# A change to a kernel

A Trainium2 kernel in raw Bass. Each change is traced through the code before it is run; then its result is given, and at the end why.

## The inputs

From the reference program:

~~~python
kernel_name = 'mk_gnn_resnorm_d2_gnn_r8_3ecc0a'
~~~

The reference program's inputs, by name, type and shape:

~~~text
x: float32 [6250, 128]
src: int32 [206250]
dst: int32 [206250]
edge_attr_128: float32 [206250, 128]
edge_attr_16: float32 [206250, 16]
edge_weight1: float32 [206250, 1]
L0_gnn_W_lin: float32 [128, 128]
L0_gnn_W_edge: float32 [128, 16]
L0_gnn_att_src: float32 [1, 4, 32]
L0_gnn_att_dst: float32 [1, 4, 32]
L0_gnn_att_edge: float32 [1, 4, 32]
L0_gnn_bias: float32 [128]
L0_gnn_ln_gamma: float32 [128]
L0_gnn_ln_beta: float32 [128]
L1_gnn_Wq: float32 [128, 128]
L1_gnn_Wk: float32 [128, 128]
L1_gnn_Wv: float32 [128, 128]
~~~

## The kernel

This version passes the check below. Parts that the changes do not touch are left out, as marked.

~~~python
import numpy as np
import concourse.bass as bass
from concourse import mybir
F32 = mybir.dt.float32
BF16 = mybir.dt.bfloat16
I32 = mybir.dt.int32
ALU = mybir.AluOpType
ACT = mybir.ActivationFunctionType
AX = mybir.AxisListType
P = 128
NODES, FEAT = 6250, 128
EDGES = 206250
HEADS0, HEADS1 = 4, 8
EDGE_DIM = 16
GROUP = 8
CHUNK_GROUPS = 12
CHUNK_TILES = GROUP * CHUNK_GROUPS
RUNS = P // HEADS0
RUN = CHUNK_TILES * P // RUNS
RUN_TILES = RUN // P
TILES = -(-EDGES // P)
CHUNKS = -(-TILES // CHUNK_TILES)
TILES0 = CHUNKS * CHUNK_TILES
GROUPS0 = TILES0 // GROUP
GROUPS1 = -(-TILES // GROUP)
LAST_TILES = TILES - (CHUNKS - 1) * CHUNK_TILES
LAST_GROUPS = -(-LAST_TILES // GROUP)
NODE_BLOCKS = -(-(NODES + P) // P)
NODE_ROWS = NODE_BLOCKS * P
XROW = FEAT + HEADS0
PARTS = 3
BATCH = 5
BATCHES = NODE_BLOCKS // BATCH
RING_COLS = 2 * CHUNK_TILES * XROW
LN_EPS = 1e-5
SLOPE = 0.2
NEG = -1e30
assert GROUP * EDGE_DIM == P and CHUNKS % 2 == 1 and BATCHES % 2 == 0
assert RUN_TILES * RUNS == CHUNK_TILES and LAST_GROUPS % 2 == 0
def counter(eng, name):
    reg = eng.alloc_register(name)
    eng.reg_mov(reg, 0)
    return reg
def window_starts(eng, regs, base_row, first_group, pass_no):
    eng.reg_load(regs, base_row[0:1, bass.DynSlice(first_group, len(regs))])
    out = []
    for reg in regs:
        eng.reg_add(reg, reg, pass_no * P)
        eng.reg_alu(reg, reg, NODES, op=ALU.min)
        out.append(eng.snap(reg, min_val=0, max_val=NODES))
    return out
def wait_here(eng, sem, value, gate):
    eng.wait_ge(sem, value)
    eng.sem_inc(gate, 1)
def program(nc, xT, xpad, src_idx0, src_idx1, dst_tile, dst_row, dst_runs, base_rep, last_rep, base_row,
            ea_turned, ea, ew, w_linT, w_lin, att, w_edge, att_edge, wqkvT, rows, ident, iota, node_of, own_tile, sel, sel_parts, fold,
            out):
    S = nc.alloc_semaphore
    def sb(name, shape, dt=F32):
        return nc.alloc_sbuf_tensor(name, shape, dt).ap()
    x_table = nc.dram_tensor("x_table", [NODE_ROWS, XROW], F32, kind="Internal").ap()
    ai_table = nc.dram_tensor("ai_table", [NODE_ROWS, 3 * HEADS0], BF16, kind="Internal").ap()
    q_table = nc.dram_tensor("q_table", [NODE_ROWS, FEAT], F32, kind="Internal").ap()
    kv_table = nc.dram_tensor("kv_table", [NODE_ROWS, 2 * FEAT], F32, kind="Internal").ap()
    ident_sb = sb("ident_sb", [P, P])
    iota_sb = sb("iota_sb", [P, P])
    iota_pass = sb("iota_pass", [P, P])
    sel_sb = sb("sel_sb", [P, P])
    fold_sb = sb("fold_sb", [PARTS * HEADS0, HEADS0])
    sel_parts_sb = sb("sel_parts_sb", [P, PARTS * HEADS0])
    drel = sb("drel", [P, TILES0])
    base_sb = sb("base_sb", [1, GROUPS0], I32)
    passes_sb = sb("passes_sb", [P, 1], I32)
    sumT = sb("sumT", [P, NODE_ROWS])
    denT = sb("denT", [PARTS * HEADS0, NODE_ROWS])
    we_att = sb("we_att", [P, GROUP * HEADS0])
    base_f = sb("base_f", [P, GROUPS0])
    node_col = sb("node_col", [P, 1])
    node_pass = sb("node_pass", [P, 1])
    ring = sb("ring", [P, RING_COLS])
    x1_rows = ring[:, RING_COLS - NODE_ROWS:]
    work = sb("work", [P, 5 * GROUP * P])
    idx0 = [sb(f"idx{i}", [P, CHUNK_TILES], I32) for i in range(2)]
    idx0_in = [S(f"idx_in{i}") for i in range(2)]
    psum = nc.alloc_psum_tensor("psum", [P, 8 * 512], F32).ap()
    bank = [psum[:, i * 512:(i + 1) * 512] for i in range(4)]
    wide = [psum[:, (4 + 2 * i) * 512:(6 + 2 * i) * 512] for i in range(2)]
    dst_i = ring[:, 0:TILES0].bitcast(I32)
    base_i = ring[:, TILES0:TILES0 + GROUPS0].bitcast(I32)
    last_i = ring[:, TILES0 + GROUPS0:TILES0 + 2 * GROUPS0].bitcast(I32)
    span_i = ring[:, TILES0 + 2 * GROUPS0:TILES0 + 3 * GROUPS0].bitcast(I32)
    at = TILES0 + 3 * GROUPS0
    att_sb = ring[:, at:at + 2 * HEADS0]
    w_lin_sb = ring[:, at + 16:at + 16 + FEAT]
    w_edge_sb = ring[:, at + 160:at + 160 + P]
    att_edge_sb = ring[:, at + 288:at + 288 + HEADS0]
    own_tile_sb = ring[:, at + 292:at + 292 + GROUP * HEADS0]
    at += 384
    W0 = FEAT + 2 * HEADS0
    rhs0 = ring[:, at:at + W0]
    at += W0
    xT_sb = ring[:, at:at + NODE_ROWS]
    at += NODE_ROWS
    table_rows = ring[:, at:at + NODE_BLOCKS * XROW].rearrange("p (b w) -> p b w", w=XROW)
    at += NODE_BLOCKS * XROW
    AI = NODE_BLOCKS * HEADS0
    ai_all = ring[:, at:at + AI]
    ai_rest = ring[:, at + AI:at + 2 * AI]
    ai_parts = ring[:, at + 2 * AI:at + 4 * AI].bitcast(BF16)[:, 0:3 * AI].rearrange("p (b s h) -> p b s h", s=3, h=HEADS0)
    ai_made = S("ai_made")
    ai_split = S("ai_split")
    ai_out = S("ai_out")
    consts_in = S("consts_in")
    ints_in = S("ints_in")
    weights_in = S("weights_in")
    folded = S("folded")
    folded_sb = S("folded_sb")
    xT_in = [S(f"xT_in{i}") for i in range(3)]
    rows_made = S("rows_made")
    rows_copied = S("rows_copied")
    rows_out = S("rows_out")
    PIECE_PAIRS = 5
# ... lines 123 to 125 left out
    assert PIECES * PIECE_NODES == NODE_ROWS and at + 4 * AI <= RING_COLS
    pair_ps = [psum[:, (2 + j) * 512:(2 + j) * 512 + 2 * W0] for j in range(PIECE_PAIRS)]
    with nc.Block() as block:
        @block.sync
        def _(sp):
# ... lines 131 to 136 left out
            with sp.Fori(0, PIECES) as i:
                sp.wait_ge(rows_copied, PIECE_PAIRS * (i + 2))
                sp.dma_start(x_table[bass.DynSlice(i * PIECE_NODES, PIECE_NODES), :].rearrange("(b p) w -> p b w", p=P),
                             table_rows[:, bass.DynSlice(i * 2 * PIECE_PAIRS, 2 * PIECE_PAIRS), :]).then_inc(rows_out, 16)
# ... lines 141 to 146 left out
        def _(pool):
# ... lines 148 to 151 left out
            pool.dma_start(idx0[0], src_idx0[0, :, :]).then_inc(idx0_in[0], 16)
# ... lines 153 to 173 left out
        def _(act):
            act.sem_inc(rows_copied, PIECE_PAIRS)
# ... lines 176 to 178 left out
                    act.activation(table_rows[:, (i * PIECE_PAIRS + j) * 2:(i * PIECE_PAIRS + j) * 2 + 2, :],
                                   pair_ps[j].rearrange("p (b w) -> p b w", b=2)[:, :, 0:XROW], ACT.Copy)\
                        .then_inc(rows_copied, 1)
        @block.vector
        def _(dve):
            dve.sem_inc(ai_made, PIECE_PAIRS)
            dve.memset(sumT, 0.0)
            dve.wait_ge(weights_in, 96)
            dve.wait_ge(folded, 1)
            dve.tensor_copy(rhs0[:, FEAT:W0], bank[0][:, 0:2 * HEADS0]).then_inc(folded_sb, 1)
            dve.tensor_tensor(out=we_att.rearrange("p (t h) -> p t h", h=HEADS0),
                              in0=bank[1][:, 0:HEADS0].unsqueeze(1).to_broadcast([P, GROUP, HEADS0]),
                              in1=own_tile_sb.rearrange("p (t h) -> p t h", h=HEADS0), op=ALU.mult)
            with dve.Fori(0, PIECES) as i:
                for j in range(PIECE_PAIRS):
                    dve.wait_ge(rows_copied, PIECE_PAIRS * (i + 1) + j + 1)
                    dve.tensor_copy(ai_all[:, bass.DynSlice((i * PIECE_PAIRS + j) * 2 * HEADS0, 2 * HEADS0)]
                                    .rearrange("p (b h) -> p b h", b=2),
                                    pair_ps[j].rearrange("p (b w) -> p b w", b=2)[:, :, XROW:W0]).then_inc(ai_made, 1)
            per_block = lambda t: t.rearrange("p (b h) -> p b h", h=HEADS0)
            dve.drain()
            dve.tensor_copy(ai_parts[:, :, 0, :], per_block(ai_all))
            for part in range(1, PARTS):
                dve.drain()
                dve.tensor_tensor(out=per_block(ai_rest if part == 1 else ai_all),
                                  in0=per_block(ai_all if part == 1 else ai_rest),
                                  in1=ai_parts[:, :, part - 1, :], op=ALU.subtract)
                dve.drain()
                last = dve.tensor_copy(ai_parts[:, :, part, :], per_block(ai_rest if part == 1 else ai_all))
            last.then_inc(ai_split, 1)
            dve.wait_ge(ints_in, 64)
            dve.tensor_copy(base_f, base_i)
            dve.tensor_tensor(out=drel.rearrange("p (g t) -> p g t", t=GROUP),
                              in0=dst_i.rearrange("p (g t) -> p g t", t=GROUP),
                              in1=base_i.unsqueeze(2).to_broadcast([P, GROUPS0, GROUP]), op=ALU.subtract)
            dve.tensor_tensor(out=span_i, in0=last_i, in1=base_i, op=ALU.subtract)
            dve.drain()
            dve.tensor_reduce(out=passes_sb, in_=span_i, axis=AX.X, op=ALU.max)
            dve.drain()
            dve.tensor_scalar(passes_sb, passes_sb, 7, None, ALU.arith_shift_right)
            dve.drain()
            dve.tensor_scalar(passes_sb, passes_sb, 1, None, ALU.add)
    shared = dict(
        x_table=x_table, ai_table=ai_table, q_table=q_table, kv_table=kv_table, xpad=xpad,
        src_idx0=src_idx0, src_idx1=src_idx1, dst_row=dst_row, dst_runs=dst_runs, ea_turned=ea_turned,
        ea=ea, ew=ew, wqkvT=wqkvT, rows=rows, out=out, ident_sb=ident_sb, iota_sb=iota_sb,
        iota_pass=iota_pass, node_col=node_col, node_pass=node_pass, sel_sb=sel_sb, sel_parts_sb=sel_parts_sb, fold_sb=fold_sb,
        drel=drel, base_f=base_f, base_sb=base_sb, passes_sb=passes_sb, sumT=sumT, denT=denT,
        we_att=we_att, ring=ring, idx0=idx0, idx0_in=idx0_in, x1_rows=x1_rows, work=work, psum=psum, bank=bank, wide=wide)
    layer0(nc, S, sb, shared)
    between(nc, S, sb, shared)
    layer1(nc, S, sb, shared)
    final(nc, S, sb, shared)
def layer0(nc, S, sb, shared):
    k = shared
    GP = GROUP * P
    onehot = [k["work"][:, u * GP:(u + 1) * GP].rearrange("p (t n) -> p t n", t=GROUP) for u in range(2)]
    message = [k["work"][:, (2 + u) * GP:(3 + u) * GP].rearrange("p (t f) -> p t f", t=GROUP) for u in range(2)]
    onehotT = [k["work"][:, 4 * GP + u * GP // 2:4 * GP + (u + 1) * GP // 2].bitcast(BF16) for u in range(2)]
    dst_all = [sb(f"dst_all{i}", [P, GP], I32) for i in range(2)]
    ea_pair = [sb(f"ea_pair{i}", [P, 2, P]) for i in range(2)]
    idx = k["idx0"]
    runs_dst = sb("runs_dst", [P, RUN + 2], I32)
    ai_win = [sb(f"ai_win{i}", [P, 3 * HEADS0], BF16) for i in range(2)]
    zeros = sb("zeros", [P, CHUNK_TILES * HEADS0], BF16)
    score = sb("score", [P, HEADS0, CHUNK_TILES])
    ex = score
    ex_parts = sb("ex_parts", [P, CHUNK_TILES, PARTS, HEADS0], BF16)
    ex_group = [sb(f"ex_group{i}", [P, GROUP, PARTS, HEADS0], BF16) for i in range(2)]
    onehot_bf = [sb(f"onehot_bf{i}", [P, GROUP, P], BF16) for i in range(2)]
    edge_change = sb("edge_change", [P, RUN + 1])
    ahead = sb("ahead", [P, RUN])
    back = sb("back", [P, RUN])
    cols = sb("cols", [P, 8])
    rowbuf = sb("rowbuf", [1, 5 * P])
    carry = sb("carry", [1, HEADS0])
    x_rows = k["ring"][:, 0:2 * CHUNK_TILES * XROW].rearrange("p (t w) -> p t w", w=XROW)
    scores_ps = k["bank"][0][:, 0:CHUNK_TILES * HEADS0]
    runs_ps = k["bank"][1][:, 0:RUN]
    small_ps = k["bank"][2]
    den_ps = [k["bank"][3 - u][0:PARTS * HEADS0, 0:P] for u in range(2)]
    sum_ps = [k["wide"][1][:, u * 512:u * 512 + P] for u in range(2)]
    idx_in = k["idx0_in"]
    gathered = [S(f"gathered{i}") for i in range(2)]
    chunk_ready = S("chunk_ready")
    rows_released = S("rows_released")
    ea_in = [S(f"ea_in{i}") for i in range(2)]
    ea_used = S("ea_used")
    ai_in = [S(f"ai_in{i}") for i in range(2)]
    dst_in = [S(f"dst_in{i}") for i in range(2)]
    dst_used = S("dst_used")
    onehotT_made = S("onehotT_made")
    scores_added = S("scores_added")
    runs_in = S("runs_in")
    runs_used = S("runs_used")
    onehot_made = S("onehot_made")
    onehot_bf_made = S("onehot_bf_made")
    msg_made = S("msg_made")
    summed = S("summed")
    scores_summed = S("scores_summed")
    zeros_set = S("zeros_set")
    dve_to_pe = S("dve_to_pe")
    pe_to_dve = S("pe_to_dve")
    shifted = S("shifted")
    exp_done = S("exp_done")
    exT_done = S("exT_done")
    ex_copied = S("ex_copied")
    pe_gate = S("pe_gate")
    pool_gate = S("pool_gate")
    dve_gate = S("dve_gate")
    HALF = CHUNK_GROUPS // 2
    STEPS = 5
    run_ends = [ahead[:, RUN - 1:RUN], cols[:, 0:1], cols[:, 1:2]]
    with nc.Block() as block:
        @block.sync
        def _(sp):
            passes = sp.value_load(k["passes_sb"][0:1, 0:1], min_val=1, max_val=NODE_BLOCKS)
            visit = counter(sp, "sp_visit0")
            regs = [sp.alloc_register(f"sp_base0{u}") for u in range(2)]
            with sp.Fori(0, CHUNKS) as s:
                sp.wait_ge(runs_used, s + 1)
                sp.dma_start(runs_dst, k["dst_runs"][bass.DynSlice(s, 1), :, :].rearrange("o p n -> (o p) n"))\
                  .then_inc(runs_in, 16)
                with sp.Fori(0, HALF // 2) as g:
                    for u in range(2):
                        n = s * HALF + 2 * g + u
                        sp.wait_ge(ea_used, n + 1)
                        sp.dma_start(ea_pair[u], k["ea_turned"][bass.DynSlice(2 * n, 2), :, :].rearrange("g p e -> p g e"))\
                          .then_inc(ea_in[u], 16)
                with sp.Fori(0, passes) as r:
                    with sp.Fori(0, HALF) as g:
                        v = sp.snap(visit)
                        first_group = s * CHUNK_GROUPS + 2 * g
                        starts = window_starts(sp, regs, k["base_sb"], first_group, r)
                        for u in range(2):
                            sp.wait_ge(dst_used, 2 * v + u + 1)
                            sp.dma_start(dst_all[u], k["dst_row"][0:1, bass.DynSlice((first_group + u) * GP, GP)]
                                         .to_broadcast([P, GP])).then_inc(dst_in[u], 16)
                            sp.wait_ge(scores_added, 2 * v + u + 1)
                            sp.dma_start(ai_win[u], k["ai_table"][bass.DynSlice(starts[u], P), :]).then_inc(ai_in[u], 16)
                        sp.reg_add(visit, visit, 1)
# ... lines 320 to 329 stand in the diff
                    if t == 4:
                        if before is not None:
                            pool.wait_ge(gathered[1 - h], before)
                            pool.sem_inc(chunk_ready, 1)
                        if following is not None:
                            pool.dma_start(idx[1 - h], k["src_idx0"][bass.DynSlice(following, 1), :, :]
                                           .rearrange("o p n -> (o p) n")).then_inc(idx_in[1 - h], 16)
            chunk(0, 0, 0, CHUNK_TILES, None, 1)
            PAIRS = CHUNKS // 2 - 1
            with pool.Fori(0, PAIRS) as i:
                chunk(1, i, 2 * i + 1, CHUNK_TILES, ALL * (i + 1), 2 * i + 2)
                chunk(0, i + 1, 2 * i + 2, CHUNK_TILES, ALL * (i + 1), 2 * i + 3)
            chunk(1, PAIRS, CHUNKS - 2, CHUNK_TILES, ALL * (PAIRS + 1), CHUNKS - 1)
            chunk(0, PAIRS + 1, CHUNKS - 1, LAST_TILES, ALL * (PAIRS + 1), None)
            pool.wait_ge(gathered[0], ALL * (PAIRS + 1) + 16 * LAST_TILES)
            pool.sem_inc(chunk_ready, 1)
        @block.tensor
        def _(pe):
            passes = pe.value_load(k["passes_sb"][0:1, 0:1], min_val=1, max_val=NODE_BLOCKS)
            d_visit = counter(pe, "pe_d_visit0")
            c_visit = counter(pe, "pe_c_visit0")
            def open_scores(s):
                pe.matmul(scores_ps, zeros[:, 0:P], zeros, start=True, stop=False)
                for g in range(CHUNK_GROUPS):
                    if g % 2 == 0:
                        pe.wait_ge(ea_in[g // 2 % 2], 16 * (s * (HALF // 2) + g // 4 + 1))
                    last = pe.matmul(scores_ps[:, g * GROUP * HEADS0:(g + 1) * GROUP * HEADS0],
                                     ea_pair[g // 2 % 2][:, g % 2, :], k["we_att"], start=False, stop=False)
                    if g % 2 == 1:
                        last.then_inc(ea_used, 1)
            def scores_group(d, g):
                pe.wait_ge(onehotT_made, d * CHUNK_GROUPS + g + 1)
                pe.wait_ge(ai_in[g % 2], 16 * (d * HALF + g // 2 + 1))
                for t in range(GROUP):
                    at = (g * GROUP + t) * HEADS0
                    for part in range(PARTS):
                        last = pe.matmul(scores_ps[:, at:at + HEADS0], onehotT[g % 2][:, t * P:(t + 1) * P],
                                         ai_win[g % 2][:, part * HEADS0:(part + 1) * HEADS0],
                                         start=False, stop=False)
                last.then_inc(scores_added, 1)
            def close_scores():
                pe.matmul(scores_ps, zeros[:, 0:P], zeros, start=False, stop=True).then_inc(scores_summed, 1)
            def maxima(s):
                pe.wait_ge(dve_to_pe, STEPS * s + 1)
                for t in range(RUN_TILES):
                    last = pe.transpose(runs_ps[:, t * P:(t + 1) * P],
                                        score.rearrange("p h (c t) -> p (h c) t", t=RUN_TILES)[:, :, t], k["ident_sb"])
                last.then_inc(pe_to_dve, 1)
                pe.wait_ge(dve_to_pe, STEPS * s + 2)
                for c in range(3):
                    last = pe.transpose(small_ps[0:1, c * P:(c + 1) * P], run_ends[c], k["ident_sb"])
                last.then_inc(pe_to_dve, 1)
                wait_here(pe, dve_to_pe, STEPS * s + 3, pe_gate)
                pe.transpose(small_ps[:, 400:401], rowbuf[0:1, 3 * P:4 * P], k["ident_sb"][0:1, 0:1]).then_inc(pe_to_dve, 1)
                pe.wait_ge(dve_to_pe, STEPS * s + 4)
                pe.transpose(small_ps[0:1, 0:P], back[:, 0:1], k["ident_sb"]).then_inc(pe_to_dve, 1)
                wait_here(pe, dve_to_pe, STEPS * s + 5, pe_gate)
                pe.transpose(small_ps[:, 402:403], rowbuf[0:1, 3 * P:4 * P], k["ident_sb"][0:1, 0:1]).then_inc(pe_to_dve, 1)
                pe.wait_ge(exp_done, s + 1)
                for t in range(RUN_TILES):
                    pe.transpose(runs_ps[:, t * P:(t + 1) * P], ahead[:, t * P:(t + 1) * P], k["ident_sb"])
                pe.matmul(small_ps[:, 404:405], k["sel_sb"], cols[:, 5:6], start=True, stop=True)
                pe.matmul(small_ps[0:PARTS * HEADS0, 406:407], k["sel_parts_sb"], cols[:, 5:6], start=True, stop=True)\
                  .then_inc(exT_done, 1)
            def sums_group(c, g):
                u = g % 2
                pe.wait_ge(msg_made, c + g + 1)
                for t in range(GROUP):
                    pe.matmul(sum_ps[u], message[u][:, t, :], onehot[u][:, t, :], start=t == 0, stop=t == GROUP - 1)
                pe.wait_ge(onehot_bf_made, c + g + 1)
                for t in range(GROUP):
                    last = pe.matmul(den_ps[u], ex_group[u][:, t, :, :].rearrange("p s h -> p (s h)"),
                                     onehot_bf[u][:, t, :], start=t == 0, stop=t == GROUP - 1)
                last.then_inc(summed, 1)
            pe.wait_ge(zeros_set, 1)
            open_scores(0)
            with pe.Fori(0, passes) as r:
                d = pe.snap(d_visit)
                for g in range(CHUNK_GROUPS):
                    scores_group(d, g)
                pe.reg_add(d_visit, d_visit, 1)
            close_scores()
            with pe.Fori(0, CHUNKS - 1) as s:
                maxima(s)
                open_scores(s + 1)
                with pe.Fori(0, passes) as r:
                    c, d = pe.snap(c_visit), pe.snap(d_visit)
                    for g in range(CHUNK_GROUPS):
                        scores_group(d, g)
                        sums_group(c, g)
                    pe.reg_add(c_visit, c_visit, CHUNK_GROUPS)
                    pe.reg_add(d_visit, d_visit, 1)
                close_scores()
            maxima(CHUNKS - 1)
            with pe.Fori(0, passes) as r:
                c = pe.snap(c_visit)
                for g in range(LAST_GROUPS):
                    sums_group(c, g)
                pe.reg_add(c_visit, c_visit, LAST_GROUPS)
        @block.scalar
        def _(act):
            passes = act.value_load(k["passes_sb"][0:1, 0:1], min_val=1, max_val=NODE_BLOCKS)
            group = counter(act, "act_group0")
            def chunk(s, groups):
                act.wait_ge(shifted, s + 1)
                act.activation(ahead, back, ACT.Exp)
                act.activation(cols[:, 5:6], cols[:, 4:5], ACT.Exp).then_inc(exp_done, 1)
                act.wait_ge(exT_done, s + 1)
                act.activation(ex.rearrange("p h (c t) -> p (h c) t", t=RUN_TILES),
                               runs_ps.rearrange("p (t q) -> p q t", t=RUN_TILES), ACT.Copy).then_inc(ex_copied, 1)
                with act.Fori(0, passes) as r:
                    with act.Fori(0, groups // 2) as g:
                        n = act.snap(group)
                        for u in range(2):
                            act.wait_ge(onehot_made, n + u + 1)
                            act.wait_ge(summed, n + u + 1)
                            act.activation(onehot_bf[u], onehot[u], ACT.Copy)
                            act.activation(ex_group[u].rearrange("p t s h -> p t (s h)"),
                                           ex_parts[:, bass.DynSlice((2 * g + u) * GROUP, GROUP), :, :]
                                           .rearrange("p t s h -> p t (s h)"), ACT.Copy).then_inc(onehot_bf_made, 1)
                        act.reg_add(group, group, 2)
            with act.Fori(0, CHUNKS - 1) as s:
                chunk(s, CHUNK_GROUPS)
            chunk(CHUNKS - 1, LAST_GROUPS)
        @block.vector
        def _(dve):
# ... lines 456 to 459 left out
            before = dve.alloc_register("dve_base_before0")
# ... lines 461 to 463 left out
            for credit, n in ((rows_released, 2), (ea_used, 2), (dst_used, 2), (scores_added, 2), (runs_used, 1),
                              (summed, 2)):
                dve.sem_inc(credit, n)
# ... lines 467 to 476 left out
            def scores_onehot(u, v, group):
                dve.wait_ge(dst_in[u], 16 * (v + 1))
                dve.wait_ge(scores_added, 2 * v + u + 1)
                dve.tensor_scalar(onehotT[u], dst_all[u], k["base_f"][:, bass.DynSlice(group, 1)],
                                  k["node_pass"], ALU.subtract, ALU.is_equal).then_inc(onehotT_made, 1)
                dve.drain().then_inc(dst_used, 1)
            def maxima(s):
# ... lines 484 to 492 left out
                dve.wait_ge(chunk_ready, s + 1)
                dve.tensor_tensor(out=score.rearrange("p h t -> p t h"),
                                  in0=scores_ps.rearrange("p (t h) -> p t h", h=HEADS0),
                                  in1=x_rows[:, bass.DynSlice((s % 2) * CHUNK_TILES, CHUNK_TILES), FEAT:XROW],
# ... lines 497 to 514 left out
                dve.memset(by_head(pen_back)[:, :, RUNS - 1:RUNS], 2 * NEG)
# ... lines 516 to 518 left out
                dve.tensor_copy(by_head(into)[:, :, 1:RUNS], by_head(over)[:, :, 0:RUNS - 1])
                dve.tensor_copy(by_head(into)[:, :, 0:1], carry3).then_inc(dve_to_pe, 1)
                dve.drain()
                dve.tensor_copy(carry3, by_head(over)[:, :, RUNS - 1:RUNS])
# ... lines 523 to 534 left out
                dve.tensor_copy(by_head(into)[:, :, 0:RUNS - 1], by_head(over)[:, :, 1:RUNS])
                dve.memset(by_head(into)[:, :, RUNS - 1:RUNS], 2 * NEG).then_inc(dve_to_pe, 1)
# ... lines 537 to 545 left out
                dve.reg_load(regs[0], k["base_sb"][0:1, bass.DynSlice(s * CHUNK_GROUPS, 1)])
                first = dve.snap(regs[0], min_val=0, max_val=NODES)
                dve.wait_ge(exT_done, s + 1)
                column = k["sumT"][:, bass.DynSlice(first, 1)]
                dve.tensor_tensor(out=column, in0=column, in1=small_ps[:, 404:405], op=ALU.mult)
                column = k["denT"][:, bass.DynSlice(first, 1)]
# ... lines 552 to 562 left out
            def make(u, s, tile):
                dve.tensor_tensor(out=onehot[u], in0=k["iota_pass"].unsqueeze(1).to_broadcast([P, GROUP, P]),
                                  in1=k["drel"][:, bass.DynSlice(s * CHUNK_TILES + tile, GROUP)].unsqueeze(2)
                                  .to_broadcast([P, GROUP, P]), op=ALU.is_equal).then_inc(onehot_made, 1)
                dve.tensor_tensor(
                    out=message[u].rearrange("p t (h f) -> p t h f", h=HEADS0),
                    in0=x_rows[:, bass.DynSlice((s % 2) * CHUNK_TILES + tile, GROUP), 0:FEAT]
                    .rearrange("p t (h f) -> p t h f", h=HEADS0),
                    in1=ex[:, :, bass.DynSlice(tile, GROUP)].rearrange("p h t -> p t h").unsqueeze(3)
                    .to_broadcast([P, GROUP, HEADS0, FEAT // HEADS0]),
                    op=ALU.mult).then_inc(msg_made, 1)
            def add(u, start, group):
                dve.wait_ge(summed, group + 3)
                for sums, part in ((k["sumT"], sum_ps[u]), (k["denT"], den_ps[u])):
                    window = sums[:, bass.DynSlice(start, P)]
                    dve.tensor_tensor(out=window, in0=window, in1=part, op=ALU.add)
            def messages(s, groups, more):
                first_pass()
                with dve.Fori(0, passes) as r:
                    def pair(g, first):
# ... lines 583 to 590 left out
                        if not first:
                            add(1, dve.snap(before, min_val=0, max_val=NODES), 2 * v - 1)
# ... lines 593 to 598 left out
                        dve.reg_mov(before, starts[1])
# ... lines 600 to 607 left out
                    add(1, dve.snap(before, min_val=0, max_val=NODES), 2 * dve.snap(c_visit) - 1)
# ... lines 609 to 618 left out
            with dve.Fori(0, CHUNKS - 1) as s:
                maxima(s)
                messages(s, CHUNK_GROUPS, True)
            maxima(CHUNKS - 1)
            messages(CHUNKS - 1, LAST_GROUPS, False)
def between(nc, S, sb, shared):
# ... lines 625 to 648 left out
    assert cut[0] <= RING_COLS - NODE_ROWS
# ... lines 650 to 677 left out
    with nc.Block() as block:
        @block.sync
        def _(sp):
# ... lines 681 to 686 left out
            with sp.Fori(0, BATCHES // 2 - 1) as i:
                for u in range(2):
                    n = 2 * i + u
                    ahead = k["xpad"][bass.DynSlice((n + 2) * (BATCH * P), BATCH * P), :].rearrange("(b p) f -> p b f", p=P)
# ... lines 691 to 695 left out
        def _(pool):
# ... lines 697 to 700 left out
            def add_bias(u, nth):
                pool.wait_ge(bias_in[u], 16 * (nth + 1))
                pool.tensor_tensor(out=blocks(x_bias[u]), in0=blocks(x_bias[u]), in1=bias, op=ALU.add)\
                    .then_inc(bias_added, 1)
            def take_one_off(u, nth):
                pool.wait_ge(xb_in[u], 16 * (nth + 1))
# ... lines 707 to 771 left out
        def _(act):
            def copy_sums(u, n):
                nodes = bass.DynSlice(n * B, B)
# ... lines 775 to 780 left out
            def batch(u, n, ahead):
# ... lines 782 to 794 left out
                act.activation(x1[:, bass.DynSlice(n * B, B)], x1s[u], ACT.Copy)
            def tables(u, n, times_written):
                if times_written is not None:
# ... lines 798 to 803 left out
                nodes = bass.DynSlice(n * BATCH * P, BATCH * P)
# ... lines 805 to 828 left out
        def _(dve):
            dve.sem_inc(sums_used, 2)
            dve.sem_inc(scaled, 2)
            dve.sem_inc(x_used, 1)
            dve.sem_inc(qkv_copied, 2)
# ... lines 834 to 859 left out
            def second_sums(u, n, nth):
# ... lines 861 to 890 left out
def layer1(nc, S, sb, shared):
    k = shared
    GP = GROUP * P
    SLOTS = 4
# ... lines 895 to 904 left out
    idx = [part(GROUP).bitcast(I32) for _ in range(SLOTS)]
    alpha = part(GROUP * HEADS1)
    edge_w = part(GROUPS1 * GROUP)
    assert cut[0] <= RING_COLS - NODE_ROWS
# ... lines 909 to 914 left out
    idx_in = [S(f"idx1_in{i}") for i in range(SLOTS)]
# ... lines 916 to 926 left out
    pool_gate = S("pool1_gate")
# ... lines 928 to 930 left out
    assert LAST_ROUND == 2 and ROUNDS > 2
# ... lines 932 to 941 left out
    with nc.Block() as block:
        @block.sync
        def _(sp):
# ... lines 945 to 947 left out
            def one_round(i, groups, r):
                n0, _ = values(sp, counts)
                starts = window_starts(sp, regs, k["base_sb"], SLOTS * i, r)
                for j in range(groups):
                    sp.wait_ge(msg_made, n0 + j + 1)
                    sp.dma_start(idx[j], k["src_idx1"][bass.DynSlice(SLOTS * i + j, 1), :, :]
                                 .rearrange("o p n -> (o p) n")).then_inc(idx_in[j], 16)
                    sp.dma_start(q_win[j], k["q_table"][bass.DynSlice(starts[j], P), :]).then_inc(q_in[j], 16)
                    sp.dma_start(w[j], k["ea"][bass.DynSlice((SLOTS * i + j) * GP, GP), :]
# ... lines 957 to 964 left out
        def _(pool):
# ... lines 966 to 968 left out
            def one_round(groups, first):
                n0, uses = values(pool, counts)
                for j in range(groups):
                    wait_here(pool, msg_made, n0 + j + 1, pool_gate)
                    wait_here(pool, idx_in[j], 16 * (uses[j] + 1), pool_gate)
                    for t in range(GROUP):
                        pool.indirect_dma_start(kv[j][:, t, :], None, k["kv_table"],
                                                bass.IndirectOffsetOnAxis(idx[j][:, t:t + 1], 0))\
# ... lines 977 to 982 left out
            def arrived(j, times):
                wait_here(pool, kv_in[j], times * (16 * GROUP), pool_gate)
                pool.sem_inc(kv_ready, 1)
            with pool.Fori(0, passes) as r:
                wait_here(pool, msg_made, values(pool, counts)[0] + SLOTS, pool_gate)
# ... lines 988 to 993 left out
        def _(pe):
# ... lines 995 to 1001 left out
            def spread(n, j, nth):
                pe.wait_ge(onehotT_made, n + 1)
                pe.wait_ge(q_in[j], 16 * (nth + 1))
# ... lines 1005 to 1033 left out
        def _(act):
            passes = act.value_load(k["passes_sb"][0:1, 0:1], min_val=1, max_val=NODE_BLOCKS)
            group = counter(act, "act_group1")
            act.wait_ge(idx_in[0], 16)
# ... lines 1038 to 1046 left out
        def _(dve):
# ... lines 1048 to 1050 left out
            before = dve.alloc_register("dve_base_before1")
            for credit, n in ((q_spread, 1), (q_used, 2), (msg_made, SLOTS)):
                dve.sem_inc(credit, n)
# ... lines 1054 to 1057 left out
            def make_onehot(i, j):
                dve.tensor_tensor(out=onehot[j], in0=k["iota_pass"].unsqueeze(1).to_broadcast([P, GROUP, P]),
                                  in1=k["drel"][:, bass.DynSlice(i * GROUP, GROUP)].unsqueeze(2)
                                  .to_broadcast([P, GROUP, P]), op=ALU.is_equal).then_inc(onehot_made, 1)
            def messages(i, n, j, nth):
                dve.wait_ge(w_in[j], 16 * (nth + 1))
# ... lines 1064 to 1073 left out
                dve.scalar_tensor_tensor(
                    out=by_tile, in0=by_tile, scalar=(FEAT // HEADS1) ** -0.5,
                    in1=edge_w[:, bass.DynSlice(i * GROUP, GROUP)].unsqueeze(2).to_broadcast([P, GROUP, HEADS1]),
# ... lines 1077 to 1083 left out
            def add(n, j, start):
                dve.wait_ge(summed, n + 1)
                window = k["sumT"][:, bass.DynSlice(start, P)]
                dve.tensor_tensor(out=window, in0=window, in1=sum_ps[j % 2], op=ALU.add)
            def one_round(i, groups, first, r):
                n0, uses = values(dve, counts)
                starts = window_starts(dve, regs, k["base_sb"], SLOTS * i, r)
                for j in range(groups):
# ... lines 1092 to 1096 left out
                    elif not first:
                        add(n0 - 1, SLOTS - 1, dve.snap(before, min_val=0, max_val=NODES))
                dve.reg_mov(before, starts[groups - 1])
                count_round(dve, counts, groups)
            with dve.Fori(0, passes) as r:
# ... lines 1102 to 1108 left out
                add(values(dve, counts)[0] - 1, LAST_ROUND - 1, dve.snap(before, min_val=0, max_val=NODES))
# ... lines 1110 to 1112 left out
def final(nc, S, sb, shared):
# ... lines 1114 to 1131 left out
    with nc.Block() as block:
        @block.scalar
        def _(act):
            def copy(u, n):
                act.activation(sT[u], k["sumT"][:, bass.DynSlice(n * B, B)], ACT.Copy).then_inc(copied, 1)
            def batch(u, n, times_written, more):
# ... lines 1138 to 1141 left out
                if times_written is not None:
# ... lines 1143 to 1176 left out
        def _(dve):
            dve.sem_inc(added, 2)
            dve.sem_inc(made, 2)
            with dve.Fori(0, BATCHES // 2) as i:
                for u in range(2):
# ... lines 1182 to 1184 left out
                    dve.tensor_tensor(out=y[u], in0=k["wide"][u][:, 0:B], in1=x1[:, bass.DynSlice(n * B, B)], op=ALU.add)\
# ... lines 1186 to 1191 left out
        def _(sp):
            with sp.Fori(0, BATCHES // 2) as i:
                for u in range(2):
                    n = 2 * i + u
                    sp.wait_ge(made, n + 3)
                    sp.dma_start(k["out"][bass.DynSlice(n * BATCH * P, BATCH * P), :].rearrange("(b p) f -> p b f", p=P),
# ... lines 1198 to 1200 left out
def kernel(x, src, dst, edge_attr_128, edge_attr_16, edge_weight1, L0_gnn_W_lin, L0_gnn_W_edge,
# ... lines 1202 to 1216 left out
    per_chunk = dst_p.reshape(CHUNKS, RUNS, RUN)
    around = np.concatenate([np.array([-1], i32), dst_p, np.array([-1], i32)])
    runs = np.stack([around[n * RUN:n * RUN + RUN + 2] for n in range(CHUNKS * RUNS)])
    dst_runs = np.tile(runs.reshape(CHUNKS, 1, RUNS, RUN + 2), (1, HEADS0, 1, 1)).reshape(CHUNKS, P, RUN + 2)
# ... lines 1221 to 1228 left out
    sel4[np.arange(HEADS0) * RUNS, np.arange(HEADS0)] = 1
    arrays = {
        "xT": xpad.T, "xpad": xpad,
        "src_idx0": src_p.reshape(CHUNKS, CHUNK_TILES, P).transpose(0, 2, 1),
# ... lines 1233 to 1263 left out
~~~

## The check

Each version is built for the chip and then run in the instruction-level simulator with its race detector on. The run must end, and the outputs must be finite and agree with the reference within bounds. A version can fail by a data race, a semaphore race, a deadlock, NaN or inf, wrong values, a read of memory that it has not written, or a refusal by the build. The simulator fills memory that was never written with NaN and refuses most reads of bytes that still belong to an earlier tile.

## Change 1, to the kernel above

~~~diff
--- before.py
+++ after.py
@@ -320,10 +320,13 @@
         @block.gpsimd
         def _(pool):
             ALL = 16 * CHUNK_TILES
+            IN_FLIGHT = 2
             def chunk(h, nth, s, tiles, before, following):
                 wait_here(pool, idx_in[h], 16 * (nth + 1), pool_gate)
                 wait_here(pool, rows_released, s + 1, pool_gate)
                 for t in range(tiles):
+                    if t >= IN_FLIGHT:
+                        wait_here(pool, gathered[h], ALL * nth + 16 * (t - IN_FLIGHT + 1), pool_gate)
                     pool.indirect_dma_start(x_rows[:, h * CHUNK_TILES + t, :], None, k["x_table"],
                                             bass.IndirectOffsetOnAxis(idx[h][:, t:t + 1], 0))\
                         .then_inc(gathered[h], 16)
~~~

### Trace

1. The diff has one file and one hunk, in layer0's gpsimd block. (a) It adds the constant `IN_FLIGHT = 2`. (b) Inside `for t in range(tiles)`, for `t >= 2`, it adds a `wait_here` on `gathered[h]` at `ALL * nth + 16 * (t - IN_FLIGHT + 1)`, with an increment of `pool_gate`. No buffer, bank, shape or index changes. The semaphores touched are `gathered[0]`, `gathered[1]` and `pool_gate`.

2. Constants. `TILES` = ceil(206250/128) = 1612, `CHUNKS` = ceil(1612/96) = 17, `LAST_TILES` = 1612 - 16*96 = 76, `ALL` = 1536, `PAIRS` = 17//2 - 1 = 7. The calls are chunk(0,0,0), seven pairs, chunk(1,7,15,96) and chunk(0,8,16,76).

3. Can the added wait ask for more than was issued? On entry to a chunk, `gathered[h]` has had `ALL * nth` promised: for h=0, nth=0 gives 0, and nth=1 (s=2) follows one full chunk of 1536; for h=1, nth=7 follows seven full chunks. Before the wait at t, t gathers of this chunk stand issued, worth 16t. The wait asks for 16(t-1). At t=2 that is 16 of 32, at t=50 it is 784 of 800, and at t=95 it is 1504 of 1520. In the last chunk t=75 asks for 1184 of 1200. Every target is covered by DMAs issued earlier, so no deadlock comes from this count.

4. Does the wait block something the gathers need? A gather needs `idx[h]` (waited by `idx_in[h]` before the loop) and the rows of half h (waited by `rows_released`). Neither depends on a later Pool instruction. The `t == 4` block now runs after gathers 0 to 4 with waits at t = 2, 3 and 4. Its `chunk_ready` increment is later in time but still depends only on gathers already queued. No cycle forms.

5. `pool_gate`: `wait_here` does `eng.wait_ge(sem, value)` and then `eng.sem_inc(gate, 1)`. No printed line of layer0 waits on `pool_gate`, so the extra increments alter no target. The value is a loop expression in `nth` plus a constant, the same kind as `16 * (nth + 1)` beside it, and needs no new operand.

6. Which increments can meet the new wait? Each gather does `.then_inc(gathered[h], 16)` on the one semaphore. Take nth=0, t=2: gathers 0 and 1 are issued with nothing between them, so both are in flight when the queue reaches the wait for 16. Is the value 16 tied to gather 0? The Trainium skill on DMA says that the 16 counts SDMA engines finishing independently, each posting +1, and that with two DMAs in flight on one semaphore a wait for 16(k+1) can pass before DMA k has landed. Eight increments from gather 0 and eight from gather 1 reach 16 just as well. The same page says one queue does not order completion.

7. Does an earlier line close it? The issue order of the Pool queue does not: issue is not completion. At t=50 the wait for 784 stands with at least gathers 48 and 49 possibly outstanding and 800 promised, so it stays ambiguous at every t from 2 on, in every chunk. With a target of 16t the wait would name all outstanding increments, but the printed target is one gather short.

8. Comparison with the old waits on this semaphore. `pool.wait_ge(gathered[1 - h], before)` asks for `ALL * (i + 1)`. At that point half 1-h has exactly that much issued, and its next gathers come only after this wait in Pool order. So these are met by one set of increments only, as is the final `ALL * (PAIRS + 1) + 16 * LAST_TILES` = 12288 + 1216 = 13504. The ambiguity is new with the added line.

9. Does the ambiguity spoil data? Vector reads `x_rows` only after `chunk_ready`, and that increment still follows the full-count wait. The new wait merely throttles issue; no buffer is reused on its strength. Values would therefore stay right, and no data race on `x_rows` arises from it. The finding concerns the semaphore itself: a wait that different, mutually unordered increments can meet.

10. Weighing. Deadlock, space, operand legality and stale data are closed by steps 3 to 5 and 9. What remains is step 6: from the first chunk at t=2, `gathered[0]` is awaited at 16 while 32 is in flight from two unordered gathers. It is present on every schedule by structure, and a race detector that follows semaphores is expected to report it at the first such wait. The remaining chance of passing rests on the detector treating gathers of one queue as ordered. The forecast is a semaphore race.

Verdict before the run: it fails with a semaphore race (chance of passing: 14 in 100).

### Result

The version failed with a semaphore race.

~~~text
SemaphoreRace: Pool (I-552) waits for semaphore $116 gathered0 >= 16, which can be met by Pool (I-547) (incremented it to 16) and also by Pool (I-550) (incremented it to 32): on hardware the wait may pass after either.
~~~

## Trying a fix

Step 6 of the trace found this fault. I-552 is the added wait at t=2 for `gathered0 >= 16`; I-547 and I-550 are gathers 0 and 1, whose increments bring the one semaphore to 16 and 32 without any order between them.

~~~diff
--- before.py
+++ after.py
@@ -260,5 +260,5 @@
     sum_ps = [k["wide"][1][:, u * 512:u * 512 + P] for u in range(2)]
     idx_in = k["idx0_in"]
-    gathered = [S(f"gathered{i}") for i in range(2)]
+    gathered = [[S(f"gathered{i}_{p}") for p in range(2)] for i in range(2)]
     chunk_ready = S("chunk_ready")
     rows_released = S("rows_released")
@@ -320,6 +320,7 @@
         @block.gpsimd
         def _(pool):
-            ALL = 16 * CHUNK_TILES
             IN_FLIGHT = 2
+            ALL = 16 * CHUNK_TILES // IN_FLIGHT
+            assert CHUNK_TILES % IN_FLIGHT == 0 and LAST_TILES % IN_FLIGHT == 0
             def chunk(h, nth, s, tiles, before, following):
                 wait_here(pool, idx_in[h], 16 * (nth + 1), pool_gate)
@@ -327,11 +328,12 @@
                 for t in range(tiles):
                     if t >= IN_FLIGHT:
-                        wait_here(pool, gathered[h], ALL * nth + 16 * (t - IN_FLIGHT + 1), pool_gate)
+                        wait_here(pool, gathered[h][t % IN_FLIGHT], ALL * nth + 16 * (t // IN_FLIGHT), pool_gate)
                     pool.indirect_dma_start(x_rows[:, h * CHUNK_TILES + t, :], None, k["x_table"],
                                             bass.IndirectOffsetOnAxis(idx[h][:, t:t + 1], 0))\
-                        .then_inc(gathered[h], 16)
+                        .then_inc(gathered[h][t % IN_FLIGHT], 16)
                     if t == 4:
                         if before is not None:
-                            pool.wait_ge(gathered[1 - h], before)
+                            for p in range(IN_FLIGHT):
+                                pool.wait_ge(gathered[1 - h][p], before)
                             pool.sem_inc(chunk_ready, 1)
                         if following is not None:
@@ -345,5 +347,6 @@
             chunk(1, PAIRS, CHUNKS - 2, CHUNK_TILES, ALL * (PAIRS + 1), CHUNKS - 1)
             chunk(0, PAIRS + 1, CHUNKS - 1, LAST_TILES, ALL * (PAIRS + 1), None)
-            pool.wait_ge(gathered[0], ALL * (PAIRS + 1) + 16 * LAST_TILES)
+            for p in range(IN_FLIGHT):
+                pool.wait_ge(gathered[0][p], ALL * (PAIRS + 1) + 16 * LAST_TILES // IN_FLIGHT)
             pool.sem_inc(chunk_ready, 1)
         @block.tensor
~~~

Each half now has one semaphore per parity of t. Before gather t, exactly t // 2 gathers of the chunk stand issued on its semaphore, and the wait names them all; the next increment is issued after it. A full chunk gives each semaphore 768, the last one 608, so the final target is 6752. The risks are two more semaphores, a left-out use of `gathered`, and two waits before one `sem_inc`; all look small. Chance of passing: 90 in 100.

The patched version passed the check.

The run confirms that a wait for everything issued on one of the split semaphores is accepted, and that the left-out lines needed no change; the patched version was not run on a chip. It cures the fault and keeps the throttle. The limit of two holds within a half only: at a chunk's start up to four gathers can be outstanding, as the per-half counts already allowed. No printed line shows another place to mend.

## Why change 1 failed

A wait on a semaphore shared by DMAs is safe if each increment that it does not count is ordered after the wait or after the increments that it counts. Gather 1's increment is ordered after neither: it is issued before the wait for 16, and nothing orders it after gather 0's. The Trainium skill's DMA page advises one semaphore per in-flight slot. Before the change, each wait on `gathered` asked for the full count, and that half's next gathers came after it.

On a chip (not run) the early wait would only loosen the throttle: `chunk_ready` still followed a full-count wait on `gathered[h]`. By the code, data would stay right.

The trace in hindsight. Step 6 decided the case, and steps 3 and 7 hold with it. Recounted and agreeing: 1612 tiles, 17 chunks, 76 last tiles, 1504 of 1520 at t=95, 1184 of 1200 at t=75, and 13504 for the final wait.

Step 8 correctly names what protected `gathered` in the passing kernel. The result settles step 10's doubt for this wait: the checker does not take the increments of the two gathers on `gathered0` as ordered, although they share one queue. Step 5 rests partly on left-out lines, since it speaks only of printed waits on `pool_gate`; the patched version keeps those increments and passes. Step 9's claim that values stay right was not tested on the failing version. The trace named no second fault, and the run of the patched version showed none.

To carry over. When a throttle is added to DMAs that share a completion semaphore, check whether each wait's target equals all increments issued so far, or whether those it leaves out are ordered after those it counts. A target one DMA short, with two unordered DMAs in flight, names no particular DMA; one semaphore per in-flight slot keeps the throttle and mends this.
